# A change to a kernel

A Trainium2 kernel in Tile for eight cores. Each change is traced through the code before it is run; then its result is given, and at the end why.

## The inputs

From the reference program:

~~~python
kernel_name = 'mk_conv_seq_d2_conv_nchw64_d6ac4a'
~~~

The reference program's inputs, by name, type and shape, before any split over the cores:

~~~text
x: bfloat16 [8, 64, 256, 256]
L0_conv_gauss_kernel: bfloat16 [9, 9]
L0_conv_w1: bfloat16 [64, 32]
L0_conv_b1: bfloat16 [32]
L0_conv_w2: bfloat16 [32, 1]
L0_conv_b2: bfloat16 [1]
L1_conv_Ws: bfloat16 [9, 64]
L1_conv_bs: bfloat16 [9]
L1_conv_W1: bfloat16 [12, 64]
L1_conv_b1: bfloat16 [12]
L1_conv_W2: bfloat16 [576, 12]
L1_conv_b2: bfloat16 [576]
L1_conv_std_ch: bfloat16 [576]
L1_conv_Wc: bfloat16 [64, 64, 3, 3]
L1_conv_bc: bfloat16 [64]
~~~

## The kernel

This version passes the check below. Parts that the changes do not touch are left out, as marked.

~~~python
import numpy as np
import ml_dtypes
import concourse.bass as bass
import concourse.tile as tile
from concourse import mybir
from concourse.libnrt import (
    PhysicalAddress,
    get_dma_mask_from_physical,
    logical_to_physical_core_id,
)
BF = mybir.dt.bfloat16
F32 = mybir.dt.float32
ALU = mybir.AluOpType
ACT = mybir.ActivationFunctionType
PSUM = bass.MemoryType.PSUM
C = 64
H = 256
W = 256
HID = 32
# ... lines 20 to 28 stand in the diff
LOAD_AHEAD = 14
NX, NY = 17, 5
def input_shard_spec():
    return {"x": (("core_a", "core_b", "hbm"), None, None, None)}
class _InOrder:
    def __init__(self, tc, engine):
        self._tc, self._engine = tc, engine
    def __getattr__(self, name):
        call = getattr(self._engine, name)
        def pinned(*a, **k):
            return self._tc.keep_in_program_order(call(*a, **k))
        return pinned
def _constants():
    p = np.arange(128)
    ident = np.eye(128)
    ones_row = np.zeros((128, 159))
    ones_row[:, 63] = 1.0
    ones_row[:, 95] = 1.0
    sw = np.zeros((128, 124))
    for q in range(2):
        for s in range(2):
            base = 64 * q + 32 * s
            sw[base : base + 9, 60 + 2 * q + s] = 1.0 / 8.0
    rb = np.zeros((128, 7 * 128))
    for ug in range(7):
# ... lines 54 to 60 stand in the diff
    bfc = np.concatenate([ident, ones_row, sw, rb], axis=1)
    avg = np.zeros((128, 128))
    avg[p[:, None] % 64 == p[None, :] % 64] = 0.5
    fc = np.concatenate([avg, tapmask], axis=1)
    return bfc.astype(ml_dtypes.bfloat16), fc.astype(np.float32)
def kernel(tc: tile.TileContext, ins: dict, outs: list) -> None:
    nc = tc.nc
    V, S, G, PE, SP = nc.vector, nc.scalar, nc.gpsimd, nc.tensor, nc.sync
    x = ins["x"]
    out = outs[0]
    bfc_np, fc_np = _constants()
# ... lines 72 to 78 stand in the diff
    npiece = len(PIECES)
    with tc.tile_pool(name="const", bufs=1) as cp:
        bfc = cp.tile(list(bfc_np.shape), BF, name="bfc")
        fc = cp.tile(list(fc_np.shape), F32, name="fcc")
        ident = bfc[:, 0:128]
        onesw = bfc[:, 128:287]
        sw = bfc[:, 287:411]
        rb = bfc[:, 411 : 411 + 896].rearrange("p (g m)->p g m", g=7)
# ... lines 87 to 92 stand in the diff
        _stage_a(tc, ins, cp, env)
        with tc.collective(
            replica_groups=[list(range(8))], shared_outs=[land[:, :, :]], sems=npiece
        ) as cc:
            _stage_b(tc, ins, outs, cp, cc, env)
def _prepare(tc, ins, cp, env):
    nc = tc.nc
    V, G, PE = (_InOrder(tc, e) for e in (nc.vector, nc.gpsimd, nc.tensor))
    tapmask, ident = env["tapmask"], env["ident"]
    w = env["w"]
    for name, shape, dt in (
        ("wst", [128, 9], BF), ("bcb", [128, 1], BF), ("bsr", [128, 9], BF), ("wcn", [64, 576], BF),
        ("w1t", [64, 12], BF), ("b1r", [128, 12], BF), ("w2r", [128, 9, 12], BF), ("b2r", [128, 9], BF),
        ("sdr", [128, 9], BF), ("wsb", [128, 64], BF), ("bsc", [128, 1], F32), ("wc", [128, 6, 128], BF),
        ("bct", [128, 1], F32), ("twice", [128, 64], BF), ("wm", [128, 1], F32), ("bsm", [128, 1], F32),
        ("bsd", [128, 9], F32),
    ):
        w[name] = cp.tile(shape, dt, name=name)
    G.dma_start(out=w["bsr"][:], in_=bass.AP(ins["L1_conv_bs"], 0, [[0, 128], [1, 9]]))
    G.dma_start(out=w["wcn"][:], in_=ins["L1_conv_Wc"][:, :, :, :].rearrange("o c y x->o (c y x)"))
    G.dma_start(out=w["w1t"][:], in_=ins["L1_conv_W1"][:, :].rearrange("m c->c m"))
    G.dma_start(out=w["b1r"][:], in_=bass.AP(ins["L1_conv_b1"], 0, [[0, 128], [1, 12]]))
    for s in range(2):
        ps = slice(64 * s, 64 * s + 64)
        G.dma_start(out=w["wst"][ps, :], in_=ins["L1_conv_Ws"][:, :].rearrange("k c->c k"))
        G.dma_start(out=w["bcb"][ps, :], in_=ins["L1_conv_bc"][:].unsqueeze(1))
        G.dma_start(
            out=w["w2r"][ps].rearrange("c t m->c (t m)"),
            in_=ins["L1_conv_W2"][:, :].rearrange("(c t) m->c (t m)", t=9),
        )
        G.dma_start(out=w["b2r"][ps, :], in_=ins["L1_conv_b2"][:].rearrange("(c t)->c t", t=9))
        G.dma_start(out=w["sdr"][ps, :], in_=ins["L1_conv_std_ch"][:].rearrange("(c t)->c t", t=9))
    def layout(ptp):
# ... lines 126 to 130 left out
        V.tensor_scalar(out=wm[:], in0=wm[:], scalar1=1.0 / 9, scalar2=None, op0=ALU.mult)
        V.memset(wsb[:], 0.0)
        for s in range(2):
            ps = slice(64 * s, 64 * s + 64)
# ... lines 135 to 139 left out
        V.tensor_scalar(out=bsm[:], in0=bsm[:], scalar1=1.0 / 9, scalar2=None, op0=ALU.mult)
        V.tensor_scalar(out=bsd[:], in0=bsr[:], scalar1=bsm[:, 0:1], scalar2=None, op0=ALU.subtract)
        V.tensor_tensor(out=bsd[:], in0=bsd[:], in1=tapmask, op=ALU.mult)
        V.reduce_sum(bsc[:], bsd[:], axis=mybir.AxisListType.X)
        V.tensor_copy(twice[0:64, :], ident[0:64, 0:64])
        V.tensor_copy(twice[64:128, :], ident[64:128, 64:128])
# ... lines 146 to 148 left out
        for t in range(9):
            for s in range(2):
                PE.transpose(
                    pw[64 * s : 64 * s + 64, t, :], wcv[:, :, t], ident[0:64, 0:64], tile_position=(0, 64 * s)
# ... lines 153 to 160 left out
def _stage_a(tc, ins, cp, env):
    nc = tc.nc
    V, S, G, PE = (_InOrder(tc, e) for e in (nc.vector, nc.scalar, nc.gpsimd, nc.tensor))
    SP = _InOrder(tc, nc.sync)
    x = ins["x"]
    bfc, fc, ident, onesw, stats = (env[k] for k in ("bfc", "fc", "ident", "onesw", "stats"))
    td, a_d, rz_d, enh_d = (env[k] for k in ("td", "a_d", "rz_d", "enh_d"))
    with (
        tc.tile_pool(name="a1", bufs=1) as p1,
        tc.tile_pool(name="a2", bufs=2) as p2,
        tc.tile_pool(name="pk", bufs=1, space=PSUM) as pk,
        tc.tile_pool(name="pt", bufs=2, space=PSUM) as ptp,
        tc.tile_pool(name="pl", bufs=4, space=PSUM) as plp,
# ... lines 174 to 181 stand in the diff
            for b in range(2):
                lo, hi = r0, r0 + 16
                if m == 0 and b == 1:
                    lo -= 4
                if m == 7 and b == 0:
                    hi += 4
                i0 = o - (r0 - lo)
                queue.dma_start(
                    out=xr[64 * b : 64 * b + 64, i0 : i0 + hi - lo, :],
                    in_=x[0, :, b * 128 + lo : b * 128 + hi, :],
                )
            if m == 0:
                G.memset(xr[0:64, 0:4, :], 0.0)
# ... lines 195 to 201 stand in the diff
        G.dma_start(out=td[:].rearrange("(a b)->a b", a=23), in_=tt[:])
        w1b = p1.tile([128, 64], BF, name="w1b")
        V.memset(w1b[:], 0.0)
        w2w = p1.tile([128, 238], BF, name="w2w")
        V.memset(w2w[:], 0.0)
        b1t = p1.tile([128, 1], BF, name="b1t")
        b2t = p1.tile([128, 1], BF, name="b2t")
        for b in range(2):
            S.dma_start(out=w1b[64 * b : 64 * b + 64, 32 * b : 32 * b + 32], in_=ins["L0_conv_w1"][:, :])
        S.dma_start(out=b1t[:], in_=bass.AP(ins["L0_conv_b1"], 0, [[0, 4], [1, 32], [1, 1]]))
        for g in range(4):
            q, b = g // 2, g % 2
            S.dma_start(
                out=w2w[32 * g : 32 * g + 32, 110 + 16 * b + q : 111 + 16 * b + q],
# ... lines 216 to 221 stand in the diff
            for side, queue in enumerate((G, SP)):
                queue.dma_start(
                    out=grev[:, side, 8 * r : 8 * r + 8],
                    in_=bass.AP(td, 24 * r + 8 * side, [[24, 16], [1, 8], [1, 8]]),
                )
        S.dma_start(out=fc[:], in_=env["fc_d"][:, :])
        b1f = p1.tile([128, 1], F32, name="b1f")
        V.tensor_copy(b1f[:], b1t[:])
        b2f = p1.tile([128, 1], F32, name="b2f")
        V.tensor_scalar(out=b2f[:], in0=b2t[:], scalar1=20.0, scalar2=None, op0=ALU.mult)
# ... lines 232 to 280 stand in the diff
            for b in range(2):
# ... lines 282 to 288 stand in the diff
            bt = p2.tile([128, 2, 32, 64], BF, name="bt", bufs=5)
            av = abs_.pop((i, b))[:].rearrange("p (r j c)->p j r c", r=8, j=32)
# ... lines 291 to 303 stand in the diff
        def sums(i):
            zp = pzp.tile([128, 64], F32, name="zp")
            zps[i] = zp
            for j in range(32):
                for side in range(2):
                    for b in range(2):
                        PE.matmul(
                            zp[64 * b : 64 * b + 64, :], onesw[:, 63 - j : 127 - j],
                            bts[(i, b)][:, side, j, :],
                            start=(j == 0 and side == 0), stop=(j == 31 and side == 1),
                            tile_position=(0, 64 * b),
                        )
        def inverse_sums(i):
            rz = p2.tile([128, 64], BF, name="rz")
            with nc.allow_low_precision("weights are bf16"):
                V.reciprocal(rz[:], zps.pop(i)[:])
            for b in range(2):
                SP.dma_start(
                    out=rz_d[i][b, :].rearrange("(j n)->j n", j=32), in_=rz[64 * b : 64 * b + 32, :]
                )
            rzb = p2.tile([128, 2048], BF, name="rzb")
            for b in range(2):
                SP.dma_start(
                    out=rzb[64 * b : 64 * b + 64, :],
                    in_=bass.AP(rz_d[i], 2048 * b, [[0, 64], [1, 2048]]),
                )
            rzbs[i] = rzb
        CUTS = (0, 7, 14, 21, 27, 33)
        def turn(i, e):
            if e == 0:
                xts[i] = p2.tile([128, 33, 128], BF, name="xt")
            k0, n = CUTS[e], CUTS[e + 1] - CUTS[e]
            pt = ptp.tile([128, 7, 128], BF, name="pt")
            for k in range(n):
                PE.transpose(
                    pt[:, k, :],
                    xs[:, k0 + k, 8 * i : 8 * i + 16, :].rearrange("p r d->p (r d)"),
                    ident,
                )
            if e in ON_ACT:
                S.copy(xts[i][:, k0 : k0 + n, :], pt[:, 0:n, :])
            else:
                V.tensor_copy(xts[i][:, k0 : k0 + n, :], pt[:, 0:n, :])
        def lows(i, cidx):
            lp = plp.tile([128, 512], F32, name="lp")
            lps[(i, cidx)] = lp
            xt = xts[i]
            for jj in range(8):
                j = 8 * cidx + jj
                for side in range(2):
                    for b in range(2):
                        PE.matmul(
                            lp[64 * b : 64 * b + 64, 64 * jj : 64 * jj + 64],
                            xt[:, j + side, 64 * b : 64 * b + 64],
                            bts[(i, b)][:, side, j, :],
                            start=side == 0, stop=side == 1,
                            tile_position=(0, 64 * b),
                        )
# ... lines 362 to 378 stand in the diff
                    op=ALU.add,
                )
        def store(i):
            G.dma_start(
                out=enh_d[:, :, :].rearrange("c (b r) w->b c (r w)", b=2)[:, :, 2048 * i : 2048 * i + 2048],
                in_=enhs[i][:].rearrange("p r w->p (r w)"),
            )
        def statistics(i):
# ... lines 387 to 434 stand in the diff
            lows(i, 1)
            if nxt:
                turn(i + 1, 2)
            inverse_sums(i)
            lows(i, 2)
            lows(i, 3)
            for cidx in range(2):
                take_low(i, cidx)
            if nxt:
# ... lines 444 to 469 stand in the diff
    bfc, fc, ident, sw, rb, avg, tapmask, stats = (
        env[k] for k in ("bfc", "fc", "ident", "sw", "rb", "avg", "tapmask", "stats")
    )
    enh_d, land, out = env["enh_d"], env["land"], outs[0]
    npiece = env["npiece"]
    with (
        tc.tile_pool(name="b1", bufs=1) as p1,
        tc.tile_pool(name="bf", bufs=16) as pf,
        tc.tile_pool(name="b2", bufs=3) as p2,
    ):
        w = env["w"]
# ... lines 481 to 571 stand in the diff
            first = np.cumsum([0] + PIECES).tolist()
            piece_of = {u: pi for pi in range(npiece) for u in range(first[pi], first[pi + 1])}
            xu, fs, sfn_of, ys, ots, sps, ssq = {}, {}, {}, {}, {}, {}, {}
            def mm(*a, **k):
                return PE.matmul(*a, **k)
            def load(u):
                last = u == NUNIT - 1
# ... lines 579 to 586 stand in the diff
                    lo, hi = 8 * u - 2 + s, 8 * u - 2 + s + nr
                    a, b = max(lo, 0), min(hi, H)
# ... lines 589 to 598 stand in the diff
                if u == 0:
                    norm(slice(0, 128), 2, 9)
                    norm(slice(64, 128), 1, 2)
                elif u == NUNIT - 1:
                    norm(slice(0, 128), 0, 1)
                    norm(slice(0, 64), 1, 2)
                else:
                    norm(slice(0, 128), 0, 9)
            def dims(u):
                return (1, 256) if u == NUNIT - 1 else (2, 512)
            def xrows(u, r0, n):
                return xu[u][:, r0 : r0 + 2 * n - 1 : 2, :]
            def filt(u):
                nq, n = dims(u)
                np_ = 64 * nq
                fp = pfp.tile([128, 512], F32, name="fp", tag="fp")
                for q in range(nq):
                    mm(
                        fp[64 * q : 64 * q + 64, 0:n], wsb[:],
                        xrows(u, 4 * q + 1, n // 256)[:, :, 1:257],
                        start=True, stop=True, tile_position=(0, 64 * q),
                    )
                f = pf.tile([128, 512], BF, name="f")
                fs[u] = f
                S.activation(f[0:np_, 0:n], fp[0:np_, 0:n], ACT.Identity, bias=bsc[0:np_, 0:1], scale=1.0)
                sq = p2.tile([128, 512], BF, name="sq", bufs=8)
# ... lines 625 to 648 stand in the diff
                nq, n = dims(u)
# ... lines 650 to 656 stand in the diff
            def slots_of(u):
                if u < NUNIT - 1:
                    return [(u, k, sl) for k, sl in enumerate(SLOTS)]
                return [(u, k, ("1", k)) for k in range(9)]
            pts = {}
            def spread(slot):
                u, k, sl = slot
                nq, n = dims(u)
                f = fs[u]
                mp = pmp.tile([128, 2, 512], F32, name="mp")
                if sl[0] == "P":
                    dx, q = sl[1:]
                    for s in range(2):
                        p0 = 64 * q + 32 * s
                        mm(mp[:, s, :], mselp[p0 : p0 + 32, dx, :], f[p0 : p0 + 32, :],
                           start=True, stop=True, tile_position=(p0, 0))
                    xv = xu[u][:, 4 * q : 4 * q + 4, dx : dx + 256].rearrange("p (a s) w->p s a w", s=2)
                    n0 = 2
                else:
                    t = 6 + sl[1] if sl[0] == "S" else sl[1]
                    for q in range(nq):
                        mm(mp[:, q, 0:n], msel[64 * q : 64 * q + 64, t, :], f[64 * q : 64 * q + 64, 0:n],
                           start=True, stop=True, tile_position=(64 * q, 0))
                    dy, dx = t // 3, t % 3
                    xv = xrows(u, dy, nq * n // 256)[:, :, dx : dx + 256].rearrange("p (q a) w->p q a w", q=nq)
                    n0 = nq
                pt = p2.tile([128, 2, 512], BF, name="pt", bufs=8)
# ... lines 684 to 745 left out
                    convs[(u, h)] = pfp.tile([128, 2, 256], F32, name="cp", tag="fp")
# ... lines 747 to 763 left out
            def ship(pi):
# ... lines 765 to 767 left out
                for arm in tc.SwitchCoreId([mybir.EngineType.Pool, mybir.EngineType.SP], n=128):
                    lg = arm.logical
                    r = lg % 8
                    if r == 0:
                        if pi == 0:
                            cc.wait_entry_barrier(synchronizes=[land[:, :, :]])
                        for s in range(2):
                            SP.dma_start(
# ... lines 776 to 778 left out
                        v = land[:, :, W * r0 : W * r1]
                        cc.wait_inc(cc.sems[pi], 3 * 16 + 4 * 8, acquire=[v])
                        SP.dma_start(
                            out=out[1:8].rearrange("r c h w->(r c) (h w)")[:, W * r0 : W * r1],
                            in_=v.rearrange("r c n->(r c) n"),
                        )
                    else:
                        dst = logical_to_physical_core_id(lg - r, arm.node_id_4, trn_type="TRN2")
                        pa = PhysicalAddress.from_phys(dst)
                        cc.remote_dma(
                            land[r - 1, :, W * r0 : W * r1].rearrange("c (a b w)->b c a w", b=2, w=W),
# ... lines 790 to 793 left out
                            dma_engine_mask=get_dma_mask_from_physical(int(arm) % 128, dst),
                        )
            groups, u0 = [], 0
            for g in GROUPS:
                groups.append(list(range(u0, u0 + g)))
                u0 += g
# ... lines 800 to 810 stand in the diff
            def window(u):
                nonlocal nfilt
                if u + LOAD_AHEAD < NUNIT:
                    load(u + LOAD_AHEAD)
                gi = group_of[u]
                g = groups[gi]
                todo, closes = [], False
                if gi + 1 < len(groups):
                    nx = groups[gi + 1]
# ... lines 820 to 823 left out
                    closes = bool(todo) and nfilt == nx[0] + len(nx)
                for v in todo:
                    normalise(v)
                later = u + 1 < NUNIT and sfn_of.get(u + 1) is None
                work = []
                if u + 1 < NUNIT and not later:
                    work.append((1, lambda: scale_filters(u + 1)))
                work += [(1, lambda v=v: filt(v)) for v in todo]
                if closes:
                    work.append((len(nx), lambda: square_sum(nx)))
                if later:
                    work.append((1, lambda: scale_filters(u + 1)))
                convs_ = [(3, lambda it=(u - 2, h, e): conv(*it)) for h in range(2) for e in range(2) if u >= 2]
                while convs_ or work:
                    if convs_:
                        queue.append(convs_.pop(0))
                    if work:
                        queue.append(work.pop(0))
# ... lines 842 to 860 left out
            for b, batch in enumerate(batches):
                products = []
                for slot in batch:
# ... lines 864 to 869 left out
                    waiting.append((due[slot[:2]], slot))
# ... lines 871 to 889 left out
~~~

## The check

Each version is built for the chip and then run in the instruction-level simulator with its race detector on. The run must end, and the outputs must be finite and agree with the reference within bounds. A version can fail by a data race, a semaphore race, a deadlock, NaN or inf, wrong values, a read of memory that it has not written, or a refusal by the build. The simulator fills memory that was never written with NaN and refuses most reads of bytes that still belong to an earlier tile. Tile gives a tile its slot at its first write; tiles of one tag take their slots in the order in which the code first writes them, while other ready work may be reordered; a deadlock over slots is found when the kernel is built.

## Change 1, to the kernel above

~~~diff
--- before.py
+++ after.py
@@ -20,9 +20,9 @@
 STD_SPATIAL = 1.4142135623730951 / 3
 NBAND = 16
 NUNIT = 33
-GROUPS = [2, 2, 4, 6, 6, 6, 7]
+GROUPS = [4, 4, 6, 6, 6, 7]
 PIECES = [2] * 14 + [1] * 4
-POOL_BLOCKS = 0
+EARLY = 4
 ON_ACT = (1, 3, 4)
 LOW_ON_ACT = (3,)
 SLOT_MODE = "ADPDPDPDA"
@@ -54,7 +54,8 @@
         for q in range(2):
             for s in range(2):
                 c0 = ug * 128 + 64 * q + 32 * s
-                rb[4 * ug + 2 * q + s, c0 : c0 + 32] = 1.0
+                for c in range(4):
+                    rb[32 * c + 4 * ug + 2 * q + s, c0 : c0 + 32] = 1.0
     tapmask = np.zeros((128, 9))
     for t in range(9):
         tapmask[p % 32 == t, t] = 1.0
@@ -72,7 +73,7 @@
     bfc_d = nc.inline_tensor(bfc_np, name="bfc")
     fc_d = nc.inline_tensor(fc_np, name="fc")
     td = nc.dram_tensor("td", [23 * 24], BF)
-    a_d = [nc.dram_tensor(f"a_d{g}", [2, 16, 512], BF) for g in range(4)]
+    a_d = [nc.dram_tensor(f"a_d{g}", [2, 16, 512], BF) for g in range(5)]
     rz_d = [nc.dram_tensor(f"rz_d{i}", [2, 2048], BF) for i in range(NBAND)]
     enh_d = nc.dram_tensor("enh_d", [C, H, W], BF)
     land = nc.dram_tensor("land", [7, C, H * W], BF)
@@ -87,6 +88,12 @@
         avg = fc[:, 0:128]
         tapmask = fc[:, 128:137]
         stats = cp.tile([128, 4 * NBAND, 6], F32, name="stats")
+        xrt = [cp.tile([128, 20, W], BF, name=f"xr{k}") for k in range(2)]
+        xfirst = [
+            xrt[u // 2][:].rearrange("p r w->p (r w)")[:, 2322 * (u % 2) : 2322 * (u % 2) + 2322]
+            .rearrange("p (r w)->p r w", w=258)
+            for u in range(EARLY)
+        ]
         w = {}
         env = locals()
         env["prepare"] = lambda: _prepare(tc, ins, cp, env)
@@ -174,8 +181,9 @@
         tc.tile_pool(name="pz", bufs=1, space=PSUM) as pzp,
     ):
         xs = p1.tile([128, 33, 136, 8], BF, name="xs")
+        xrt, xfirst = env["xrt"], env["xfirst"]
         def load_x(m, queue):
-            xr = p2.tile([128, 20, W], BF, name="xr")
+            xr = xrt[m % 2]
             o = 4 if m == 0 else 0
             n = 20 if m in (0, 7) else 16
             r0 = 16 * m
@@ -195,7 +203,10 @@
             if m == 7:
                 G.memset(xr[64:128, 16:20, :], 0.0)
             return xr, o, n
-        chunks = {0: load_x(0, SP), 1: load_x(1, SP)}
+        warm = p1.tile([128, 1], F32, name="warm")
+        G.memset(warm[:], 0.0)
+        S.activation(warm[:], warm[:], ACT.Exp)
+        chunks = {0: load_x(0, SP)}
         tt = p1.tile([23, 24], BF, name="tt")
         V.memset(tt[:], 1e30)
         G.dma_start(out=tt[7:16, 7:16], in_=ins["L0_conv_gauss_kernel"][:, :])
@@ -216,6 +227,7 @@
                 in_=ins["L0_conv_w2"][:, :],
             )
         S.dma_start(out=b2t[:], in_=bass.AP(ins["L0_conv_b2"], 0, [[0, 128], [1, 1]]))
+        chunks[1] = load_x(1, S)
         SP.dma_start(out=bfc[:], in_=env["bfc_d"][:, :])
         grev = p1.tile([128, 2, 64], BF, name="grev")
         for r in range(8):
@@ -232,49 +244,56 @@
         onec = p1.tile([128, 1], F32, name="onec")
         V.memset(onec[:], 1.0)
         gm = p1.tile([128, 2, 64], BF, name="gm")
-        V.tensor_copy(gm[:], grev[:, :, ::-1])
         G.memset(xs[:, 0, :, 0:4], 0.0)
         G.memset(xs[:, 32, :, 4:8], 0.0)
-        def strips(m):
+        def strips(m, e):
             xr, o, n = chunks[m]
             d0 = 0 if m == 0 else 16 * m + 4
             v = xr[:, 0:n, 4:252].rearrange("p r (k d)->p k r d", d=8)
-            G.tensor_copy(xs[:, 1:32, d0 : d0 + n, :], v)
-            G.tensor_copy(xs[:, 0, d0 : d0 + n, 4:8], xr[:, 0:n, 0:4])
-            G.tensor_copy(xs[:, 32, d0 : d0 + n, 0:4], xr[:, 0:n, 252:256])
+            e.tensor_copy(xs[:, 1:32, d0 : d0 + n, :], v)
+            e.tensor_copy(xs[:, 0, d0 : d0 + n, 4:8], xr[:, 0:n, 0:4])
+            e.tensor_copy(xs[:, 32, d0 : d0 + n, 0:4], xr[:, 0:n, 252:256])
         hss = {}
-        def kmap_hidden(g, jj):
+        def kmap_hidden(g, jj, e=S, early=False):
             m = 2 * g + jj // 4
             xr, o, n = chunks[m]
-            hp = (plp if g == 0 else pk).tile([128, 512], F32, name="hp", tag="lp" if g == 0 else "hp")
+            hp = (plp if early else pk).tile([128, 512], F32, name="hp", tag="lp" if early else "hp")
             for q in range(2):
                 r = o + 4 * (jj % 4) + 2 * q
                 PE.matmul(
                     hp[64 * q : 64 * q + 64, :], w1b[:], xr[:, r : r + 2, :],
                     start=True, stop=True, tile_position=(0, 64 * q),
                 )
-            hs = p2.tile([128, 512], BF, name="hs", bufs=10)
-            S.activation(hs[:], hp[:], ACT.Relu, bias=b1f[:, 0:1], scale=1.0)
+            hs = p2.tile([128, 512], BF, name="hs", bufs=9)
+            if e is S:
+                S.activation(hs[:], hp[:], ACT.Relu, bias=b1f[:, 0:1], scale=1.0)
+            else:
+                V.tensor_scalar(
+                    out=hs[:], in0=hp[:], scalar1=b1f[:, 0:1], scalar2=0.0, op0=ALU.add, op1=ALU.max
+                )
             hss[(g, jj)] = hs
-        def kmap_out(g):
+        def kmap_sum(g, jjs):
             ksp = pk.tile([128, 128], F32, name="ksp", tag="hp")
-            for jj in range(8):
+            for jj in jjs:
                 hs = hss.pop((g, jj))
                 for ch in range(4):
                     off = 110 - 32 * ch - 2 * jj
                     PE.matmul(
                         ksp[:], w2w[:, off : off + 128], hs[:, 128 * ch : 128 * ch + 128],
-                        start=jj == 0 and ch == 0, stop=jj == 7 and ch == 3,
+                        start=jj == jjs[0] and ch == 0, stop=jj == jjs[-1] and ch == 3,
                     )
             t0 = p1.tile([128, 128], F32, name="t0")
             S.activation(t0[:], ksp[:], ACT.Relu, bias=b2f[:, 0:1], scale=20.0)
             t1 = p1.tile([128, 128], F32, name="t1")
             S.activation(t1[:], t0[:], ACT.Square, bias=onec[:, 0:1], scale=1.0)
-            V.reciprocal(t0[:], t1[:])
+            return t1
+        def kmap_out(t1, kg):
+            t2 = p1.tile([128, 128], F32, name="t2")
+            V.reciprocal(t2[:], t1[:])
             at = p1.tile([128, 128], BF, name="at")
-            V.tensor_scalar(out=at[:], in0=t0[:], scalar1=-4.5, scalar2=None, op0=ALU.mult)
+            V.tensor_scalar(out=at[:], in0=t2[:], scalar1=-4.5, scalar2=None, op0=ALU.mult)
             SP.dma_start(
-                out=a_d[g][:, :, :].rearrange("b j (h n)->h (b j) n", h=4), in_=at[:]
+                out=a_d[kg][:, :, :].rearrange("b j (h n)->h (b j) n", h=4), in_=at[:]
             )
         bts, zps, rzbs, abs_, xts, lps, ts, enhs = ({} for _ in range(8))
         def load_a(i):
@@ -282,7 +301,7 @@
                 ab = p2.tile([128, 2048], BF, name="ab", bufs=3)
                 SP.dma_start(
                     out=ab[:],
-                    in_=bass.AP(a_d[i // 4], b * 8192 + (i % 4) * 2048, [[0, 128], [1, 2048]]),
+                    in_=bass.AP(a_d[i // 2 if i < 4 else i // 4 + 1], b * 8192 + (i % 4) * 2048, [[0, 128], [1, 2048]]),
                 )
                 abs_[(i, b)] = ab
         def exponents(i, b):
@@ -291,13 +310,9 @@
             for side in range(2):
                 gv = gm[:, side, :].rearrange("p (r c)->p r c", r=8).unsqueeze(1)
                 bv = bt[:, side, :, :].rearrange("p j (r c)->p j r c", r=8)
-                split = 32 - POOL_BLOCKS if b == 0 and side == 1 else 32
-                for e, lo, hi in ((G, split, 32), (V, 0, split)):
-                    if hi > lo:
-                        e.tensor_tensor(
-                            out=bv[:, lo:hi], in0=av[:, lo:hi],
-                            in1=gv.to_broadcast([128, hi - lo, 8, 8]), op=ALU.mult,
-                        )
+                V.tensor_tensor(
+                    out=bv, in0=av, in1=gv.to_broadcast([128, 32, 8, 8]), op=ALU.mult
+                )
             bts[(i, b)] = bt
         def exps(i, b):
             S.activation(bts[(i, b)][:], bts[(i, b)][:], ACT.Exp)
@@ -362,17 +377,19 @@
         def take_low(i, cidx):
             if cidx == 0:
                 ts[i] = p2.tile([128, 2048], BF, name="t", bufs=2)
-            e = S.copy if cidx in LOW_ON_ACT else V.tensor_copy
+            e = S.copy if cidx in LOW_ON_ACT or i == NBAND - 1 else V.tensor_copy
             e(ts[i][:, 512 * cidx : 512 * cidx + 512], lps.pop((i, cidx))[:])
-        def add_x(i):
+        def divide(i, e=G):
+            t = ts[i]
+            e.tensor_tensor(out=t[:], in0=t[:], in1=rzbs.pop(i)[:], op=ALU.mult)
+        def add_x(i, engines=(G, G)):
             t = ts.pop(i)
-            G.tensor_tensor(out=t[:], in0=t[:], in1=rzbs.pop(i)[:], op=ALU.mult)
             enh = p2.tile([128, 8, W], BF, name="enh", bufs=3)
             enhs[i] = enh
             ev = enh[:].rearrange("p r (j c)->p j r c", c=8)
             tv = t[:].rearrange("p (j r c)->p j r c", j=32, r=8)
-            for h in range(2):
-                G.tensor_tensor(
+            for h, e in enumerate(engines):
+                e.tensor_tensor(
                     out=ev[:, :, :, 4 * h : 4 * h + 4],
                     in0=tv[:, :, :, 4 * h : 4 * h + 4],
                     in1=xs[:, h : h + 32, 8 * i + 4 : 8 * i + 12, 4 - 4 * h : 8 - 4 * h],
@@ -387,48 +404,58 @@
             ef = enhs.pop(i)[:].rearrange("p r w->p (r w)")
             for q in range(4):
                 V.bn_stats(stats[:, 4 * i + q, :], ef[:, 512 * q : 512 * q + 512])
-        closing = []
-        items = [(g, jj) for g in range(1, 4) for jj in range(8)]
-        for jj in range(8):
-            kmap_hidden(0, jj)
-        strips(0)
-        chunks[2] = load_x(2, G)
-        kmap_out(0)
+        for jj in range(4):
+            kmap_hidden(0, jj, e=(S, V)[jj % 2], early=True)
+        kmap_out(kmap_sum(0, range(4)), 0)
         load_a(0)
+        for jj in range(4, 8):
+            kmap_hidden(0, jj, early=True)
+        strips(0, V)
+        V.tensor_copy(gm[:], grev[:, :, ::-1])
+        kmap_out(kmap_sum(0, range(4, 8)), 1)
+        chunks[2] = load_x(2, SP)
         load_a(1)
-        strips(1)
-        chunks[3] = load_x(3, G)
         layout = env["prepare"]()
+        for e in range(5):
+            turn(0, e)
         for b in range(2):
             exponents(0, b)
             exps(0, b)
+        strips(1, V)
+        chunks[3] = load_x(3, SP)
+        for jj in range(4):
+            kmap_hidden(1, jj, e=V, early=True)
         exponents(1, 0)
-        for e in range(5):
-            turn(0, e)
-        for it in items[:5]:
-            kmap_hidden(*it)
-        del items[:5]
+        strips(2, G)
+        strips(3, G)
         sums(0)
+        items = [(1, jj) for jj in range(4, 8)] + [(g, jj) for g in (2, 3) for jj in range(8)]
+        kmap = None
         for i in range(NBAND):
             nxt = i + 1 < NBAND
-            def hide():
-                if items:
-                    it = items.pop(0)
-                    kmap_hidden(*it)
-                    if it[1] == 7:
-                        closing.append(it[0])
-            for g in closing:
-                kmap_out(g)
-            closing.clear()
-            if i + 2 < NBAND:
-                load_a(i + 2)
-            hide()
-            if i > 0:
+            if i in (1, 2):
+                chunks[i + 3] = load_x(i + 3, SP)
+            elif i in (5, 7):
+                chunks[(i + 7) // 2] = load_x((i + 7) // 2, SP)
+            if i > 0 and nxt:
+                divide(i - 1)
                 add_x(i - 1)
                 store(i - 1)
             if nxt:
                 exps(i + 1, 0)
                 exponents(i + 1, 1)
+            if kmap is not None:
+                kmap_out(kmap, (i + 2) // 4 + 1)
+                kmap = None
+            if i + 2 < NBAND:
+                load_a(i + 2)
+            closes = None
+            for it in items[:2]:
+                kmap_hidden(*it)
+                if it[1] == 7:
+                    closes = it[0]
+            del items[:2]
+            if nxt:
                 turn(i + 1, 0)
                 turn(i + 1, 1)
             lows(i, 0)
@@ -444,26 +471,42 @@
                 exps(i + 1, 1)
                 turn(i + 1, 3)
                 turn(i + 1, 4)
-            hide()
             if i + 2 < NBAND:
                 exponents(i + 2, 0)
-            hide()
             for cidx in range(2, 4):
                 take_low(i, cidx)
-            if i > 1:
+            if closes is not None:
+                kmap = kmap_sum(closes, range(8))
+            if nxt and i > 1:
                 statistics(i - 2)
             if i == 1:
                 layout(ptp)
             if nxt:
                 sums(i + 1)
-            if i + 2 < 8:
-                strips(i + 2)
-                if i + 4 < 8:
-                    chunks[i + 4] = load_x(i + 4, G)
-        add_x(NBAND - 1)
-        store(NBAND - 1)
-        statistics(NBAND - 2)
-        statistics(NBAND - 1)
+            if i in (4, 6, 8, 10):
+                strips(i // 2 + 2, G)
+            if i == 12:
+                for u in range(EARLY):
+                    G.memset(xfirst[u][:, :, 0:258:257], 0.0)
+                G.memset(xfirst[0][:, 0:2, :], 0.0)
+            if i == 13:
+                for u in range(EARLY):
+                    for s in range(2):
+                        lo, hi = 8 * u - 2 + s, 8 * u + 7 + s
+                        a = max(lo, 0)
+                        SP.dma_start(
+                            out=xfirst[u][64 * s : 64 * s + 64, a - lo : hi - lo, 1:257], in_=enh_d[:, a:hi, :]
+                        )
+        i = NBAND - 1
+        divide(i - 1, V)
+        add_x(i - 1, (G, V))
+        store(i - 1)
+        statistics(i - 2)
+        statistics(i - 1)
+        divide(i, V)
+        add_x(i, (V, V))
+        store(i)
+        statistics(i)
 def _stage_b(tc, ins, outs, cp, cc, env):
     nc = tc.nc
     V, S, G, PE, SP = nc.vector, nc.scalar, nc.gpsimd, nc.tensor, nc.sync
@@ -481,91 +524,19 @@
         wsb, bsc, wc, twice, bct, w1t, b1r, w2r, b2r, sdr = (
             w[k] for k in ("wsb", "bsc", "wc", "twice", "bct", "w1t", "b1r", "w2r", "b2r", "sdr")
         )
+        G, PE, V, S = (_InOrder(tc, e) for e in (nc.gpsimd, nc.tensor, nc.vector, nc.scalar))
         msel = p1.tile([128, 9, 128], BF, name="msel")
         mselp = p1.tile([128, 3, 128], BF, name="mselp")
         rstd = p1.tile([128, 1], F32, name="rstd")
         nb = p1.tile([128, 1], F32, name="nb")
-        with tc.tile_pool(name="bs", bufs=1) as q1, tc.tile_pool(name="bsp", bufs=1, space=PSUM) as qp:
-            mv = q1.tile([128, 2], F32, name="mv")
-            V.bn_aggr(mv[:], stats[:].rearrange("p a b->p (a b)"))
-            m2 = q1.tile([128, 2], F32, name="m2")
-            V.tensor_copy(m2[:, 0:1], mv[:, 0:1])
-            V.tensor_tensor(out=m2[:, 1:2], in0=mv[:, 0:1], in1=mv[:, 0:1], op=ALU.mult)
-            V.tensor_tensor(out=m2[:, 1:2], in0=m2[:, 1:2], in1=mv[:, 1:2], op=ALU.add)
-            mp = qp.tile([128, 2], F32, name="mp")
-            PE.matmul(mp[:], avg, m2[:], start=True, stop=True)
-            ms = q1.tile([128, 2], F32, name="ms")
-            V.tensor_copy(ms[:], mp[:])
-            var = q1.tile([128, 1], F32, name="var")
-            V.tensor_tensor(out=var[:], in0=ms[:, 0:1], in1=ms[:, 0:1], op=ALU.mult)
-            V.tensor_tensor(out=var[:], in0=ms[:, 1:2], in1=var[:], op=ALU.subtract)
-            V.tensor_scalar(out=var[:], in0=var[:], scalar1=0.0, scalar2=1e-5, op0=ALU.max, op1=ALU.add)
-            S.activation(var[:], var[:], ACT.Sqrt)
-            V.reciprocal(rstd[:], var[:])
-            V.tensor_tensor(out=nb[:], in0=ms[:, 0:1], in1=rstd[:], op=ALU.mult)
-            pooled = q1.tile([128, 1], F32, name="pooled")
-            V.tensor_tensor(out=pooled[:], in0=ms[:, 0:1], in1=rstd[:], op=ALU.mult)
-            V.tensor_tensor(out=pooled[:], in0=pooled[:], in1=nb[:], op=ALU.subtract)
-            V.tensor_scalar(out=nb[:], in0=nb[:], scalar1=-1.0, scalar2=None, op0=ALU.mult)
-            pob = q1.tile([64, 128], BF, name="pob")
-            V.tensor_copy(pob[:], pooled[0:64, :].to_broadcast([64, 128]))
-            hb = qp.tile([128, 12], F32, name="hb")
-            PE.matmul(hb[:], pob[:], w1t[:], start=True, stop=True)
-            hv = q1.tile([128, 12], F32, name="hv")
-            V.tensor_tensor(out=hv[:], in0=hb[:], in1=b1r[:], op=ALU.add)
-            V.tensor_scalar(out=hv[:], in0=hv[:], scalar1=0.0, scalar2=None, op0=ALU.max)
-            pr = q1.tile([128, 9, 12], F32, name="pr")
-            V.tensor_tensor(out=pr[:], in0=w2r[:], in1=hv[:].unsqueeze(1).to_broadcast([128, 9, 12]), op=ALU.mult)
-            cf = q1.tile([128, 9], F32, name="cf")
-            V.reduce_sum(cf[:], pr[:], axis=mybir.AxisListType.X)
-            V.tensor_tensor(out=cf[:], in0=cf[:], in1=b2r[:], op=ALU.add)
-            cm = q1.tile([128, 1], F32, name="cm")
-            V.reduce_sum(cm[:], cf[:], axis=mybir.AxisListType.X)
-            V.tensor_scalar(out=cm[:], in0=cm[:], scalar1=1.0 / 9, scalar2=None, op0=ALU.mult)
-            V.tensor_scalar(out=cf[:], in0=cf[:], scalar1=cm[:, 0:1], scalar2=None, op0=ALU.subtract)
-            c2 = q1.tile([128, 9], F32, name="c2")
-            V.tensor_tensor(out=c2[:], in0=cf[:], in1=cf[:], op=ALU.mult)
-            cv = q1.tile([128, 1], F32, name="cv")
-            V.reduce_sum(cv[:], c2[:], axis=mybir.AxisListType.X)
-            S.activation(cv[:], cv[:], ACT.Sqrt, scale=1.0 / 8)
-            V.tensor_scalar(out=cv[:], in0=cv[:], scalar1=1e-10, scalar2=None, op0=ALU.add)
-            V.reciprocal(cv[:], cv[:])
-            V.tensor_scalar(out=cf[:], in0=cf[:], scalar1=cv[:, 0:1], scalar2=None, op0=ALU.mult)
-            V.tensor_tensor(out=cf[:], in0=cf[:], in1=sdr[:], op=ALU.mult)
-            ce = q1.tile([128, 2, 2, 32], BF, name="ce")
-            V.memset(ce[:], 0.0)
-            for s in range(2):
-                ps = slice(64 * s, 64 * s + 64)
-                for q in range(2):
-                    V.tensor_copy(ce[ps, q, s, 0:9], cf[ps, :])
-            ctp = qp.tile([128, 128], BF, name="ctp")
-            PE.transpose(ctp[:], ce[:].rearrange("p q s t->p (q s t)"), ident)
-            cts = q1.tile([128, 128], BF, name="cts")
-            V.tensor_copy(cts[:], ctp[:])
-            for t in range(9):
-                V.tensor_scalar(
-                    out=msel[:, t, :], in0=cts[:], scalar1=tapmask[:, t : t + 1], scalar2=None, op0=ALU.mult
-                )
-            for q in range(2):
-                for s in range(2):
-                    V.tensor_copy(ce[:, q, s, 0:9], cf[:])
-            ctq = qp.tile([128, 128], BF, name="ctq")
-            PE.transpose(ctq[:], ce[:].rearrange("p q s t->p (q s t)"), ident)
-            for dx in range(3):
-                for e in range(2):
-                    V.tensor_scalar(
-                        out=mselp[:, dx, 64 * e : 64 * e + 64], in0=ctq[:, 64 * e : 64 * e + 64],
-                        scalar1=tapmask[:, 3 * e + dx : 3 * e + dx + 1], scalar2=None, op0=ALU.mult,
-                    )
         with (
             tc.tile_pool(name="pm", bufs=2, space=PSUM) as pmp,
             tc.tile_pool(name="ps", bufs=1, space=PSUM) as psp,
             tc.tile_pool(name="pf", bufs=2, space=PSUM) as pfp,
         ):
-            G, PE, V, S = (_InOrder(tc, e) for e in (nc.gpsimd, nc.tensor, nc.vector, nc.scalar))
-            xbuf = [p1.tile([128, 9, 258], BF, name=f"xu{i}") for i in range(NX)]
+            xbuf = env["xfirst"] + [p1.tile([128, 9, 258], BF, name=f"xu{i}")[:] for i in range(EARLY, NX)]
             ybuf = [p1.tile([128, 5, 258], BF, name=f"y{i}") for i in range(NY)]
-            for i in range(NX):
+            for i in range(EARLY, NX):
                 G.memset(xbuf[i][:, :, 0:258:257], 0.0)
             for i in range(NY):
                 G.memset(ybuf[i][:, :, 0:258:257], 0.0)
@@ -579,8 +550,8 @@
                 nr = 3 if last else 9
                 xt = xbuf[u % NX]
                 xu[u] = xt
-                if u == 0:
-                    G.memset(xt[:, 0:2, :], 0.0)
+                if u < EARLY:
+                    return
                 if last:
                     G.memset(xt[:, 0:nr, :], 0.0)
                 for s in range(2):
@@ -589,10 +560,10 @@
                     SP.dma_start(
                         out=xt[64 * s : 64 * s + 64, a - lo : b - lo, 1:257], in_=enh_d[:, a:b, :]
                     )
-            def normalise(u):
+            def normalise(u, e=V):
                 xt = xu[u]
                 def norm(ps, r0, r1):
-                    V.tensor_scalar(
+                    e.tensor_scalar(
                         out=xt[ps, r0:r1, 1:257], in0=xt[ps, r0:r1, 1:257],
                         scalar1=rstd[ps, 0:1], scalar2=nb[ps, 0:1], op0=ALU.mult, op1=ALU.add,
                     )
@@ -625,24 +596,28 @@
                 S.activation(sq[0:np_, 0:n], fp[0:np_, 0:n], ACT.Square, bias=bsc[0:np_, 0:1], scale=1.0)
                 ssq[u] = sq
             def square_sum(us):
-                ss = pfp.tile([64, 512], F32, name="ss", tag="fp")
+                ss = pfp.tile([128, 128], F32, name="ss", tag="fp")
                 for ug, u in enumerate(us):
                     nq, n = dims(u)
                     np_ = 64 * nq
-                    mm(
-                        ss[:, 0:n], sw[0:np_, 60 - 4 * ug : 124 - 4 * ug], ssq.pop(u)[0:np_, 0:n],
-                        start=ug == 0, stop=ug == len(us) - 1, tile_position=(0, 0),
-                    )
+                    sq = ssq.pop(u)
+                    for c in range(n // 128):
+                        end = max(v for v in us if dims(v)[1] > 128 * c)
+                        mm(
+                            ss[32 * c : 32 * c + 32, :], sw[0:np_, 60 - 4 * ug : 92 - 4 * ug],
+                            sq[0:np_, 128 * c : 128 * c + 128],
+                            start=ug == 0, stop=u == end, tile_position=(0, 32 * c),
+                        )
+                sd = p1.tile([128, 128], F32, name="sd")
+                S.activation(sd[:], ss[:], ACT.Sqrt)
+                V.tensor_scalar(
+                    out=sd[:], in0=sd[:], scalar1=1.0 / STD_SPATIAL, scalar2=1e-10 / STD_SPATIAL,
+                    op0=ALU.mult, op1=ALU.add,
+                )
+                rs = p2.tile([128, 128], BF, name="rs", bufs=2)
+                with nc.allow_low_precision("bf16 filters"):
+                    V.reciprocal(rs[:], sd[:])
                 R = 4 * len(us)
-                sd = p1.tile([64, 512], F32, name="sd")
-                S.activation(sd[0:R, :], ss[0:R, :], ACT.Sqrt)
-                V.tensor_scalar(
-                    out=sd[0:R, :], in0=sd[0:R, :], scalar1=1.0 / STD_SPATIAL, scalar2=1e-10 / STD_SPATIAL,
-                    op0=ALU.mult, op1=ALU.add,
-                )
-                rs = p2.tile([64, 512], BF, name="rs", bufs=2)
-                with nc.allow_low_precision("bf16 filters"):
-                    V.reciprocal(rs[0:R, :], sd[0:R, :])
                 for v in us:
                     sfn_of[v] = (rs, R, v - us[0])
             def scale_filters(u):
@@ -650,7 +625,9 @@
                 np_ = 64 * nq
                 rs, R, ug = sfn_of[u]
                 rp = pfp.tile([128, 512], F32, name="rp", tag="fp")
-                mm(rp[:, 0:n], rb[0:R, ug, :], rs[0:R, 0:n], start=True, stop=True, tile_position=(0, 0))
+                for c in range(n // 128):
+                    mm(rp[:, 128 * c : 128 * c + 128], rb[32 * c : 32 * c + R, ug, :], rs[32 * c : 32 * c + R, :],
+                       start=True, stop=True, tile_position=(32 * c, 0))
                 f = fs[u]
                 V.tensor_tensor(out=f[0:np_, 0:n], in0=f[0:np_, 0:n], in1=rp[0:np_, 0:n], op=ALU.mult)
             SLOTS = [("P", 0, 0), ("P", 0, 1), ("P", 1, 0), ("P", 1, 1), ("P", 2, 0), ("P", 2, 1), ("S", 0), ("S", 1), ("S", 2)]
@@ -800,11 +777,92 @@
             assert u0 == NUNIT
             for u in range(min(NUNIT, LOAD_AHEAD)):
                 load(u)
-            for u in groups[0]:
-                normalise(u)
+            X_ = mybir.AxisListType.X
+            mv = p1.tile([128, 2], F32, name="mv")
+            V.bn_aggr(mv[:], stats[:].rearrange("p a b->p (a b)"))
+            m2 = p1.tile([128, 2], F32, name="m2")
+            V.tensor_copy(m2[:, 0:1], mv[:, 0:1])
+            V.scalar_tensor_tensor(
+                out=m2[:, 1:2], in0=mv[:, 0:1], scalar=mv[:, 0:1], in1=mv[:, 1:2], op0=ALU.mult, op1=ALU.add
+            )
+            mp0 = pmp.tile([128, 2, 512], F32, name="mp")
+            PE.matmul(mp0[:, 0, 0:2], avg, m2[:], start=True, stop=True)
+            ms = p1.tile([128, 2], F32, name="ms")
+            V.tensor_copy(ms[:], mp0[:, 0, 0:2])
+            var = p1.tile([128, 1], F32, name="var")
+            V.scalar_tensor_tensor(
+                out=var[:], in0=ms[:, 0:1], scalar=ms[:, 0:1], in1=ms[:, 1:2], op0=ALU.mult, op1=ALU.subtract
+            )
+            V.tensor_scalar(out=var[:], in0=var[:], scalar1=0.0, scalar2=-1.0, op0=ALU.min, op1=ALU.mult)
+            V.tensor_scalar(out=var[:], in0=var[:], scalar1=1e-5, scalar2=None, op0=ALU.add)
+            S.activation(var[:], var[:], ACT.Sqrt)
+            V.reciprocal(rstd[:], var[:])
+            V.scalar_tensor_tensor(
+                out=nb[:], in0=ms[:, 0:1], scalar=-1.0, in1=rstd[:], op0=ALU.mult, op1=ALU.mult
+            )
+            normalise(0)
+            filt(0)
+            normalise(2, G)
+            normalise(3, G)
+            pooled = p1.tile([128, 1], F32, name="pooled")
+            V.scalar_tensor_tensor(
+                out=pooled[:], in0=ms[:, 0:1], scalar=rstd[:, 0:1], in1=nb[:], op0=ALU.mult, op1=ALU.add
+            )
+            pob = p1.tile([64, 128], BF, name="pob")
+            V.tensor_copy(pob[:], pooled[0:64, :].to_broadcast([64, 128]))
+            hb = pmp.tile([128, 2, 512], F32, name="mp")
+            PE.matmul(hb[:, 0, 0:12], pob[:], w1t[:], start=True, stop=True)
+            normalise(1)
+            filt(1)
+            hv = p1.tile([128, 12], F32, name="hv")
+            V.tensor_tensor(out=hv[:], in0=hb[:, 0, 0:12], in1=b1r[:], op=ALU.add)
+            V.tensor_scalar(out=hv[:], in0=hv[:], scalar1=0.0, scalar2=None, op0=ALU.max)
+            pr = p1.tile([128, 9, 12], F32, name="pr")
+            V.tensor_tensor(out=pr[:], in0=w2r[:], in1=hv[:].unsqueeze(1).to_broadcast([128, 9, 12]), op=ALU.mult)
+            cf = p1.tile([128, 9], F32, name="cf")
+            V.reduce_sum(cf[:], pr[:], axis=X_)
+            V.tensor_tensor(out=cf[:], in0=cf[:], in1=b2r[:], op=ALU.add)
+            cm = p1.tile([128, 1], F32, name="cm")
+            V.reduce_sum(cm[:], cf[:], axis=X_)
+            V.tensor_scalar(out=cm[:], in0=cm[:], scalar1=1.0 / 9, scalar2=None, op0=ALU.mult)
+            V.tensor_scalar(out=cf[:], in0=cf[:], scalar1=cm[:, 0:1], scalar2=None, op0=ALU.subtract)
+            c2 = p1.tile([128, 9], F32, name="c2")
+            V.tensor_tensor(out=c2[:], in0=cf[:], in1=cf[:], op=ALU.mult)
+            cv = p1.tile([128, 1], F32, name="cv")
+            V.reduce_sum(cv[:], c2[:], axis=X_)
+            S.activation(cv[:], cv[:], ACT.Sqrt, scale=1.0 / 8)
+            V.tensor_scalar(out=cv[:], in0=cv[:], scalar1=1e-10, scalar2=None, op0=ALU.add)
+            V.reciprocal(cv[:], cv[:])
+            V.scalar_tensor_tensor(
+                out=cf[:], in0=cf[:], scalar=cv[:, 0:1], in1=sdr[:], op0=ALU.mult, op1=ALU.mult
+            )
+            cq = p1.tile([128, 4, 32], BF, name="cq")
+            V.tensor_copy(cq[:, :, 0:9], cf[:].unsqueeze(1).to_broadcast([128, 4, 9]))
+            ctq = pmp.tile([128, 2048], BF, name="ctq", tag="mp")
+            PE.transpose(ctq[:, 0:128], cq[:].rearrange("p a t->p (a t)"), ident)
+            ce = p1.tile([128, 2, 2, 32], BF, name="ce")
+            G.memset(ce[:], 0.0)
+            for s in range(2):
+                ps = slice(64 * s, 64 * s + 64)
+                V.tensor_copy(ce[ps, :, s, 0:9], cf[ps, :].unsqueeze(1).to_broadcast([64, 2, 9]))
+            ctp = pmp.tile([128, 2048], BF, name="ctp", tag="mp")
+            PE.transpose(ctp[:, 0:128], ce[:].rearrange("p q s t->p (q s t)"), ident)
+            V.tensor_tensor(
+                out=mselp[:].rearrange("p d (e c)->p d e c", e=2),
+                in0=ctq[:, 0:128].rearrange("p (e c)->p e c", e=2).unsqueeze(1).to_broadcast([128, 3, 2, 64]),
+                in1=tapmask[:, 0:6].rearrange("p (e d)->p d e", d=3).unsqueeze(3).to_broadcast([128, 3, 2, 64]),
+                op=ALU.mult,
+            )
+            cts = p1.tile([128, 128], BF, name="cts")
+            V.tensor_copy(cts[:], ctp[:, 0:128])
+            for u in groups[0][2:]:
                 filt(u)
             square_sum(groups[0])
             scale_filters(0)
+            for t in (6, 7, 8, 0, 1, 2, 3, 4, 5):
+                G.tensor_scalar(
+                    out=msel[:, t, :], in0=cts[:], scalar1=tapmask[:, t : t + 1], scalar2=None, op0=ALU.mult
+                )
             queue = []
             group_of = {u: gi for gi, g in enumerate(groups) for u in g}
             nfilt = len(groups[0])
~~~

### Trace

1. The hunks in order.
   - Constants: `GROUPS` has six entries (4,4,6,6,6,7), sum 33; `EARLY = 4`.
   - `rb` is repeated at partitions 32c for c 0..3.
   - `a_d` grows to 5 DRAM tensors.
   - `xrt` (2 const tiles) replaces the rotating `xr`; `xfirst` gives four views on them.
   - Stage A prologue: warm-up Exp, `chunks[1]` loaded from S, `strips(m, e)`, `kmap_hidden` with engine choice, `kmap_sum`/`kmap_out` split, `load_a` index.
   - `exponents` on V only; `divide` split from `add_x`; loop reordered; early memsets of `xfirst` at i 12 and early loads at i 13.
   - Stage B: pools "bs"/"bsp" removed; `xbuf` begins with `xfirst`; `load` returns for u < 4; `normalise` takes an engine; `square_sum` writes [128,128] in four column tiles; `scale_filters` uses four row tiles; the statistics chain moves after the loads, with tags "mp" and a new tile `cq`.

2. `xrt` reuse: is a chunk overwritten before its last reader in program order? Chunk 2 goes to `xrt[0]` after `strips(0, V)` and `kmap_hidden(0, 0..3)`; chunk 3 to `xrt[1]` after `strips(1, V)` and jj 4..7. Chunk 4 is loaded at i=1, after `strips(2, G)` and `kmap_hidden(1, 0..3)`. Items go two a trip: (1,4),(1,5) at i=0 and (1,6),(1,7) at i=1, so chunk 5 at i=2 follows the last read of chunk 3. Chunk 6 at i=5 follows `strips(4)` at i=4 and (2,0..3) at i=2,3. Chunk 7 at i=7 follows `strips(5)` at i=6 and (2,4..7) at i=4,5. The last items run at i=9 and `strips(7)` at i=10. The views are first written at i=12. Order is kept.

3. Are the `xs` rows there for `turn`? `turn(i+1)` reads rows 8(i+1) to 8(i+1)+15. At i=5, turn(6) needs 48..63; chunk 3 gives 52..67 and chunk 2 the rest, both from the prologue. At i=9, turn(10) needs 80..95, chunk 5 gives 84..99 at i=6. At i=12, turn(13) needs 104..119, chunks 6 and 7 give 100 and up by i=10. Covered.

4. `a_d` indices: the halves of group 0 go to 0 and 1, and `i // 2` reads them at offset `(i % 4) * 2048`. Group 1 closes at i=1, and `kmap_out` at i=2 uses (2+2)//4+1 = 2 before `load_a(4)`, index 4//4+1 = 2. Group 2: closed at i=5, written at i=6 to 3, read by `load_a(8)` from 3. Group 3: i=9, then i=10, index 4, read by `load_a(12)`. `hs` needs 8 live of 9 slots. Closed.

5. `xfirst`: 2 × 2322 = 4644 elements fit in 5120. For u=0 the DMA fills rows 2..8 (s=0) and 1..8 (s=1); `G.memset(xfirst[0][:, 0:2, :], 0.0)` gives the rest, and columns 0 and 257 are cleared for all four. The enh rows read reach 31, stored with bands 0 to 3, long before i=13. `load(u)` for u=17..20 reuses these views through `xbuf[u % NX]`. All bytes are written.

6. `statistics`: trips 2..14 take 0..12, the tail 13, 14, 15. `divide` takes 0..13 in the loop and 14, 15 after it. Every band once.

7. Statistics chain: `var` is min(mean² − E[x²], 0)·(−1) + 1e-5, which equals the earlier max form; `nb` is −mean·rstd, `pooled` mean·rstd + nb. The "mp" tag has 2 slots of 4 KiB; `ctq` as [128,2048] BF is also 4 KiB. mp0, hb, ctq, ctp follow one another, each earlier one read before its slot is needed. No cycle appears.

8. `cq`: who writes columns 9..31 of each group? `cq = p1.tile([128, 4, 32], BF, name="cq")` is new. The only write is `V.tensor_copy(cq[:, :, 0:9], ...)`, so 36 of 128 columns are written. The next use is `PE.transpose(ctq[:, 0:128], cq[:].rearrange("p a t->p (a t)"), ident)`, which reads all 128. The former code used `ce`, cleared whole by `V.memset(ce[:], 0.0)`, and rewrote only 0:9 for the second transpose. The new memset, `G.memset(ce[:], 0.0)`, clears `ce`, another tile, and comes after. The printed hunk is continuous between the tile and the transpose, so no unseen line can fill it.

9. Could those bytes be harmless downstream? The 92 unwritten columns become partitions 32a+9 to 32a+31 of `ctq`. `mselp` multiplies by `tapmask`, which is 0 there, yet NaN times 0 is NaN. `mselp[p0 : p0 + 32, dx, :]` in `spread` then contracts over those rows, so every output of a "P" slot would be hit. The transpose itself already reads the unwritten bytes: either NaN fill or the remains of a stage A tile.

10. `ce`: cleared whole by G, then columns 0:9 copied per half by V, then transposed. That tile is complete, which shows the gap in `cq` by contrast.

11. `square_sum`: four column tiles at partitions 32c of one bank. On the Trainium skill's PSUM page a start clears only the quadrants written, so groups in different quadrants do not disturb each other. For the last group, `end` for c=2,3 is u=31 and for c=0,1 u=32. Rows past R get 0 from `sw`, and the reciprocal of 1e-10/STD_SPATIAL is finite. Good.

12. `scale_filters`: the four matmuls use `tile_position=(32 * c, 0)`, different row tiles, and all write `rp`, one bank, all four quadrants. Does anything keep them apart? The Trainium skill's PSUM page says two TensorE writes from different row tiles of one tiling mode into one bank × quadrant raise a collision, and queue order alone does not separate them. `spread` puts its row tiles in separate banks (`mp[:, s, :]`), while here all share one. This is a real second hazard, though whether the simulator models it is not stated. It comes after the `cq` transpose on the in-order PE queue: `scale_filters(0)` follows `square_sum(groups[0])`.

13. Ranking: the read of unwritten `cq` columns occurs on every schedule and earlier on PE than any row-tile collision. NaN in the output would be its consequence; the read itself is met first. The forecast is a failure by reading memory never written under that name, with the bank conflict of step 12 second.

Verdict before the run: it reads memory that it has not written, or goes out of bounds (chance of passing: 4 in 100).

### Result

The version failed with a data race.

~~~text
concourse.bass_interp.WorkerRaceCondition: Worker process crashed during simulation: 1 (exit code 1), 2 (exit code 1), 3 (exit code 1), 4 (exit code 1), 5 (exit code 1), 6 (exit code 1), 7 (exit code 1), 8 (exit code 1)
Worker 1 raised bass_rust.PsumBankConflict: PSUM bank conflict (core 0): PE WRITE(rp_6239) and the earlier PE WRITE(rp_6239) both use PSUM bank 7, partitions 0-31, and nothing orders them: the earlier instruction is PE instruction #9725 and engine PE is only synchronized with PE instructions through #9723. PSUM collision: two Tensor Engine matmuls from different row tiles (stationary operands at SBUF partitions 0 and 32, tiling mode 32x128) write the same PSUM bank quadrant (partitions 0-127 and 0-127) without ordering. The PE array runs different row tiles of one tiling mode concurrently; on  [cut]
Prior Instruction I-6240 :  PE Matmult wait:S[DVE_88]>=309 out=[dt.float32@rp_6239_set:[[512, 128], [1, 128]]] in=[dt.bfloat16@rs_6237_set:[[128, 16], [1, 128]], dt.bfloat16@bfc_97_set+411:[[1307, 16], [1, 128]]] start_tensor_calc=True stop_tensor_calc=True tile_size=(32, 128) tile_position=(0, 0) ldweights=False  layer=timed_kernel
Current Instruction I-6241 :  PE Matmult out=[dt.float32@rp_6239_set+128:[[512, 128], [1, 128]]] in=[dt.bfloat16@rs_6237_set+4096:[[128, 16], [1, 128]], dt.bfloat16@bfc_97_set+42235:[[1307, 16], [1, 128]]] start_tensor_calc=True stop_tensor_calc=True tile_size=(32, 128) tile_position=(32, 0) ldweights=False  layer=timed_kernel
Prior Instruction Traceback:
File "kernel.py", line 104, in kernel
_stage_b(tc, ins, outs, cp, cc, env)
File "kernel.py", line 861, in _stage_b
scale_filters(0)
File "kernel.py", line 629, in scale_filters
mm(rp[:, 128 * c : 128 * c + 128], rb[32 * c : 32 * c + R, ug, :], rs[32 * c : 32 * c + R, :],
~~~

## Trying a fix

Step 12 found it: in `scale_filters(0)`, I-6240 (#9725, row tile 0) and I-6241 (row tile 32) both write `rp_6239`, bank 7, unordered; the message is cut. One row tile must do all the broadcasting. Step 8's unwritten `cq` columns are cleared too.

~~~diff
--- before.py
+++ after.py
@@ -615,7 +615,10 @@
                     op0=ALU.mult, op1=ALU.add,
                 )
-                rs = p2.tile([128, 128], BF, name="rs", bufs=2)
+                rs = p2.tile([128, 512], BF, name="rs", bufs=2)
+                V.memset(rs[:], 0.0)
                 with nc.allow_low_precision("bf16 filters"):
-                    V.reciprocal(rs[:], sd[:])
+                    for c in range(4):
+                        pc = slice(32 * c, 32 * c + 32)
+                        V.reciprocal(rs[pc, 128 * c : 128 * c + 128], sd[pc, :])
                 R = 4 * len(us)
                 for v in us:
@@ -626,7 +629,5 @@
                 rs, R, ug = sfn_of[u]
                 rp = pfp.tile([128, 512], F32, name="rp", tag="fp")
-                for c in range(n // 128):
-                    mm(rp[:, 128 * c : 128 * c + 128], rb[32 * c : 32 * c + R, ug, :], rs[32 * c : 32 * c + R, :],
-                       start=True, stop=True, tile_position=(32 * c, 0))
+                mm(rp[:, 0:n], rb[:, ug, :], rs[:, 0:n], start=True, stop=True)
                 f = fs[u]
                 V.tensor_tensor(out=f[0:np_, 0:n], in0=f[0:np_, 0:n], in1=rp[0:np_, 0:n], op=ALU.mult)
@@ -838,4 +839,5 @@
             )
             cq = p1.tile([128, 4, 32], BF, name="cq")
+            V.memset(cq[:], 0.0)
             V.tensor_copy(cq[:, :, 0:9], cf[:].unsqueeze(1).to_broadcast([128, 4, 9]))
             ctq = pmp.tile([128, 2048], BF, name="ctq", tag="mp")
~~~

With `rs` zero outside its four diagonal blocks, one matmul over 128 partitions and up to 512 columns gives the same values from one row tile. Rows past R are finite and meet zeros in `rb`. Two `rs` slots grow by 1536 bytes per partition together, in stage B only. The `cq` memset removes possible NaN. Faults after `scale_filters(0)`, such as in the last group's 64-row matmuls on column tiles, remain possible. Chance of passing: 77 in 100.

The patched version passed the check.

The pass confirms that one full-height matmul per unit removes the bank conflict, and that nothing later in the check fails; it was not run on a chip. The patch cures the fault. It gives up the four row tiles of `scale_filters`, splits the reciprocal in four and adds a memset of `rs`; `square_sum` keeps its column tiles. A single row tile is not the only cure: row tiles that write separate banks, or writes that a wait orders, would also satisfy the rule. The `cq` memset completes that tile, but no run tested it alone.

## Why change 1 failed

The rule that decides the case is on the Trainium skill's PSUM page: software must order two TensorE writes from different row tiles of one tiling mode into one bank × quadrant. Disjoint columns do not help, and queue order is not enough. Before the change one matmul at (0, 0) wrote all columns, so `rp` had a single row tile.

A run on a chip would be expected to go wrong too: that page measured error 1004 at four or more columns, and here there are 128. This kernel was not run on a chip.

The trace in hindsight. Step 13 went wrong. It ranked `cq` first because that read is earlier on PE and "occurs on every schedule". Step 12 had already found the real fault, but left open whether the simulator models it. The printed check does not name bank conflicts, but the result shows that the simulator reports one as a data race.

Steps 8 and 9 correctly say that the printed lines write only 36 of the 128 columns of `cq`. Step 9 allowed for NaN fill or the remains of an earlier tile; step 13 and the verdict took the read to fail in either case. It precedes `scale_filters(0)` on PE, yet the failing run got that far, so the read was not refused. The print does not show why. The patched version clears `cq` as well, so its pass does not tell whether the unwritten columns would have spoiled the output.

The counts in steps 2 to 7 and 11 hold on recount.

To carry over. When one matmul is split over row tiles, check that no two row tiles of one tiling mode write the same PSUM bank and quadrant unless a wait or an explicit drain orders them, because disjoint columns and PE queue order do not separate them. A bank of its own for each row tile is the simple way. Let such a certain bank conflict outrank a partly written tile whose read the simulator may not refuse and whose leftover bytes may be finite.
